# A change to a kernel

A Trainium2 kernel in raw Bass. Each change is traced through the code before it is run; then its result is given, and at the end why.

## The inputs

The reference program's inputs, by name, type and shape:

~~~text
L0_attn_hidden_states: float32 [8, 1024, 256]
L0_attn_norm_w: float32 [256]
L0_attn_norm_b: float32 [256]
L0_attn_in_proj_w: float32 [256, 1024]
L0_attn_conv_w: float32 [512, 4]
L0_attn_conv_b: float32 [512]
L0_attn_x_proj_w: float32 [512, 96]
L0_attn_dt_proj_w: float32 [64, 512]
L0_attn_dt_proj_b: float32 [512]
L0_attn_A_log: float32 [512, 16]
L0_attn_D_param: float32 [512]
L0_attn_out_proj_w: float32 [512, 256]
L0_ffn_w_gate: float32 [704, 256]
L0_ffn_w_up: float32 [704, 256]
L0_ffn_w_down: float32 [256, 704]
~~~

## The kernel

This version passes the check below. Parts that the changes do not touch are left out, as marked.

~~~python
from contextlib import ExitStack
import concourse.bass as bass
from concourse import mybir
ALU = mybir.AluOpType
ACT = mybir.ActivationFunctionType
AX_X = mybir.AxisListType.X
F32 = mybir.dt.float32
BF16 = mybir.dt.bfloat16
I32 = mybir.dt.int32
P = 128
EPS = 1e-5
QBLOCK = 16
MAGIC = 1.5 * 2.0**22
EXPONENT = 0x7F800000
BELOW_ONE = 1.0 - 2.0**-23
KNEE = 2.0**22 * 77.0 / 64.0
ROOT = (0.17 * 2.0**22) ** 0.5
def span(eng, step, first, last, body, base):
    lo = body
    rounds = (last - body - lo) // body
    for i in range(first, lo):
        step(i, base + i)
    with eng.Fori(0, rounds) as it:
        for j in range(body):
            step(lo + j, it * body + (base + lo + j))
    for i in range(lo + rounds * body, last):
        step(i, base + i)
def blocks(ap):
    return ap.rearrange("p (n b) -> p n b", b=QBLOCK)
def spread(ap):
    return ap.unsqueeze(2).to_broadcast([ap.shape[0], ap.shape[1], QBLOCK])
class Alloc:
    def __init__(self, nc, ctx, prefix):
        self.nc, self.ctx, self.prefix = nc, ctx, prefix
    def sb(self, name, shape, dt=F32):
        return self.ctx.enter_context(self.nc.sbuf_tensor(self.prefix + name, shape, dt))
    def ps(self, name, shape, dt=F32):
        return self.ctx.enter_context(self.nc.psum_tensor(self.prefix + "ps_" + name, shape, dt))
    def sem(self, name):
        return self.nc.alloc_semaphore(name=self.prefix + name)
CHUNKS = 4
SLOTS = 16
NCH = 8
NST = 16
TAPS = 4
RANK = 64
QT = 256
RING = 8
class MixerConstants:
    def __init__(self, a, D, DI, XP):
        KD = D // P
# ... lines 52 to 61 left out
        self.aneg = a.sb("a_neg", [P, DI // NCH])
# ... lines 63 to 72 left out
def prepare(nc, ctx, block, pst, w_gate, w_up, w_down, ident, wgu, wd, wgu_out, wd_out, stored, const, norm_w,
            norm_b, in_proj_w, conv_w, conv_b, x_proj_w, dt_proj_w, dt_proj_b, A_log, D_param, out_proj_w):
    F, D = w_gate.shape
    RG = 88
    NG = F // RG
    ND = D // P
    KD = -(-F // P)
    LASTK = F - (KD - 1) * P
    DI = conv_w.shape[0]
# ... lines 82 to 85 left out
    amax, scale, recip = ([a.sb(f"{name}{w}", [r.shape[0], r.shape[1] // QBLOCK]) for w, r in enumerate(raw)]
                          for name in ("amax", "scale", "recip"))
# ... lines 88 to 118 left out
    def _(sp):
        sp.dma_start(raw[0][:, :].rearrange("p (s d) -> p s d", s=NG),
                     w_gate.rearrange("(s p) d -> p s d", p=RG)).then_inc(loaded[0], 16)
        sp.dma_start(raw[1][:, :].rearrange("p (s d) -> p s d", s=NG),
                     w_up.rearrange("(s p) d -> p s d", p=RG)).then_inc(loaded[1], 16)
        sp.dma_start(raw[2][:, :].rearrange("p (s f) -> p s f", s=ND),
                     w_down.rearrange("(s p) f -> p s f", p=P)).then_inc(loaded[2], 16)
        loads = [(const.w_in[:, :, :], in_proj_w.rearrange("(k p) n -> p k n", p=P)),
                 (const.w_x[:, :, :], x_proj_w.rearrange("(c p) n -> p c n", p=P)),
                 (const.w_dt[:, :], dt_proj_w),
                 (const.w_out[:, :, :], out_proj_w.rearrange("(c p) n -> p c n", p=P)),
                 (const.cw[:, :, :], conv_w.rearrange("(c p) j -> p c j", p=P)),
                 (alog[:, :], A_log.rearrange("(g d) n -> g (d n)", d=NCH))]
        vectors = [(const.cb, conv_b), (const.dtb, dt_proj_b), (const.dpar, D_param),
                   (const.nw, norm_w), (const.nb, norm_b)]
        for to, of in loads:
            sp.dma_start(to, of).then_inc(mixer_loaded, 16)
        for to, of in vectors:
            for k in range(to.shape[1]):
                sp.dma_start(to[:, k:k + 1], of[k * P:(k + 1) * P].rearrange("(p a) -> p a", a=1))\
                  .then_inc(mixer_loaded, 16)
    @block.gpsimd
    def _(pool):
        nc.gpsimd.memset(ident[:, :], 0.0).then_inc(ident_zero, 1)
        pool.wait_ge(ident_zero, 1)
        nc.gpsimd.affine_select(out=ident[:, :], in_=ident[:, :], compare_op=ALU.not_equal, fill=1.0,
                                base=0, pattern=[[-1, P]], channel_multiplier=1).then_inc(ident_done, 1)
        G = nc.gpsimd
        def divide(w):
            pool.wait_ge(scales_done, w + 1)
            G.tensor_tensor(blocks(xn[w][:, :]), blocks(raw[w][:, :]), spread(recip[w][:, :]), ALU.mult)\
             .then_inc(divided, 1)
        divide(0)
        divide(1)
        steps = [0]
        def then(ins):
            steps[0] += 1
            ins.then_inc(const_step, 1)
            pool.wait_ge(const_step, steps[0])
        G.memset(const.mhalf[:, :], -0.5)
        G.memset(const.one_eps[:, :], 1.0 + EPS)
        G.memset(const.eps_sq[:, :], EPS * EPS)
        G.memset(const.minus[:, :], -1.0)
        G.memset(const.zeros[:, :, :], 0.0)
        G.memset(const.sel_bc[:, :, :], 0.0)
        G.memset(const.red[:, :, :, :], 0.0)
        then(G.memset(const.sel[:, :, :], 0.0))
        for i in range(4):
            for s in range(3):
                then(G.affine_select(out=const.sel[:, i, :].rearrange("p (n d) -> p n d", d=NCH),
                                     in_=const.sel[:, i, :].rearrange("p (n d) -> p n d", d=NCH),
                                     compare_op=ALU.not_equal, fill=1.0, base=-(32 * s + 8 * i),
                                     pattern=[[0, NST], [-1, NCH]], channel_multiplier=1))
        for wh in range(2):
            v = const.sel_bc[:, wh, :].rearrange("p (n d) -> p n d", d=NCH)
            then(G.affine_select(out=v, in_=v, compare_op=ALU.not_equal, fill=1.0,
                                 base=-(RANK + NST * wh), pattern=[[-1, NST], [0, NCH]], channel_multiplier=1))
        pool.wait_ge(red8_done, 1)
        for i in range(4):
            G.tensor_copy(const.red[:, i, i, :], red8[:, :])
        divide(2)
    @block.vector
    def _(dve):
        steps = [0]
        def then(ins):
            steps[0] += 1
            ins.then_inc(dve_step, 1)
            dve.wait_ge(dve_step, steps[0])
        def block_scales(w):
            m, s, r = amax[w], scale[w], recip[w]
            dve.wait_ge(loaded[w], 16)
            then(nc.vector.tensor_reduce(m[:, :], blocks(raw[w][:, :]), AX_X, ALU.max,
                                         apply_absolute_value=True))
            then(nc.vector.tensor_scalar(s[:, :], m[:, :], 1.0 / 6.0, 1e-12, ALU.mult, ALU.max))
            then(nc.vector.reciprocal(r[:, :], s[:, :]))
            nc.vector.tensor_scalar(r[:, :], r[:, :], BELOW_ONE, None, ALU.mult).then_inc(scales_done, 1)
        def to_grid(w):
            xs, es = xn[w][:, :], e[w][:, :]
            dve.wait_ge(divided, w + 1)
            then(nc.vector.tensor_scalar(es.bitcast(I32), xs.bitcast(I32), EXPONENT, None, ALU.bitwise_and))
            then(nc.vector.tensor_scalar(es, es, 1.0, None, ALU.max))
            then(nc.vector.scalar_tensor_tensor(xs, es, MAGIC, xs, ALU.mult, ALU.add))
            then(nc.vector.scalar_tensor_tensor(xs, es, MAGIC, xs, ALU.mult, ALU.subtract, reverse1=True))
            nc.vector.tensor_tensor(blocks(raw[w][:, :]), blocks(xs), spread(scale[w][:, :]), ALU.mult)\
              .then_inc(quantised, 1)
        block_scales(0)
        block_scales(1)
        to_grid(0)
        block_scales(2)
        dve.wait_ge(ident_done, 1)
        nc.vector.tensor_reduce(red8[:, :], ident[:, :].rearrange("p (n d) -> p d n", d=NCH), AX_X, ALU.add)\
          .then_inc(red8_done, 1)
        to_grid(1)
        to_grid(2)
    @block.tensor
    def _(pe):
        pe.wait_ge(ident_done, 1)
        for n, (w, src, rows, cols, dst) in enumerate(turns):
            pe.wait_ge(quantised, w + 1)
            if n >= 2:
                pe.wait_ge(kept, n - 1)
            nc.tensor.transpose(pst[0:cols, n % 2, 0:rows], src, ident[0:rows, 0:rows]).then_inc(turned, 1)
        pe.wait_ge(alog_sorted, 1)
        pe.wait_ge(kept, len(turns) - 1)
        nc.tensor.transpose(pst[:, len(turns) % 2, 0:DI // NCH], alog_nd[:, :], ident[0:DI // NCH, 0:DI // NCH])\
          .then_inc(alog_turned, 1)
    @block.scalar
    def _(act):
        for n, (w, src, rows, cols, dst) in enumerate(turns):
            if w == 1 and turns[n - 1][0] == 0:
                act.wait_ge(ident_done, 1)
                act.wait_ge(mixer_loaded, mixer_loads)
                nc.scalar.activation(alog_nd[:, :].rearrange("g (n d) -> g n d", d=NCH),
                                     alog[:, :].rearrange("g (d n) -> g n d", d=NCH), ACT.Copy)\
                  .then_inc(alog_sorted, 1)
                for c in range(CHUNKS):
                    nc.scalar.activation(const.d_diag[:, c, :], ident[:, :], ACT.Copy, scale=const.dpar[:, c:c + 1])
                    for t in range(TAPS):
                        nc.scalar.activation(const.conv_diag[:, c, t, :], ident[:, :], ACT.Copy,
                                             scale=const.cw[:, c, t:t + 1])
            act.wait_ge(turned, n + 1)
            nc.scalar.activation(dst, pst[0:cols, n % 2, 0:rows], ACT.Copy).then_inc(kept, 1)
        act.wait_ge(alog_turned, 1)
        nc.scalar.activation(const.aneg[:, :], pst[:, len(turns) % 2, 0:DI // NCH], ACT.Exp).then_inc(alog_exp, 1)
        act.wait_ge(alog_exp, 1)
        nc.scalar.activation(const.aneg[:, :], const.aneg[:, :], ACT.Copy, scale=-1.0)
        act.wait_ge(kept, len(turns))
        act.dma_start(wgu_out, wgu[:, :, :]).then_inc(stored, 16)
        act.dma_start(wd_out[:, 0:KD - 1, :], wd[:, 0:KD - 1, :]).then_inc(stored, 16)
        act.dma_start(wd_out[0:LASTK, KD - 1, :], wd[0:LASTK, KD - 1, :]).then_inc(stored, 16)
# ... lines 249 to 298 left out
def ffn(nc, ctx, block, ps_turned, call, sig, src, dst, ident, wgu, wd,
        prepared=None, stored=None, wgu_in=None, wd_in=None, dst_normed=None, const=None):
    T, D = src.shape[0] // (2 * P), src.shape[1]
    F = wgu.shape[2] // 2
    NX, NH = D // QBLOCK, F // QBLOCK
    KX, KH = D // P, -(-F // P)
    LASTK = F - (KH - 1) * P
# ... lines 306 to 340 left out
    LATE = 0 if dst_normed is None else 2
# ... lines 342 to 346 left out
    V = nc.vector
    def on(j, i, off):
        return j + off >= 0 and (not isinstance(i, int) or j + off < T)
    def load_count(t, tj):
        return 16 * (t // 8 + 1) if isinstance(t, int) else (t - tj % 8) * 2 + 16
    def store_count(t, tj, ring):
        return 16 * (t // ring + 1) if isinstance(t, int) else (t - tj % ring) * (16 // ring) + 16
    @block.sync
    def _(sp):
        def pair(dram, t):
            return dram[bass.ds(t * (2 * P), 2 * P), :].rearrange("(t p) d -> p t d", p=P)
        def step(j, i):
            if on(j, i, -2):
                sp.wait_ge(sig.y_done, i * 2 - 2)
            if on(j, i, 6):
                sp.dma_start(x[:, (j + 6) % 8, :, :], pair(src, i + (6 - base))).then_inc(sig.x_loaded[(j + 6) % 8], 16)
            if on(j, i, -2):
                sp.dma_start(pair(dst, i - (base + 2)), y[:, (j - 2) % 4, :, :]).then_inc(sig.y_stored[(j - 2) % 4], 16)
            if dst_normed is not None and on(j, i, -5):
                sp.wait_ge(sig.yn_done, i - 4)
                sp.dma_start(pair(dst_normed, i - (base + 5)), yn[:, (j - 5) % 2, :, :])                  .then_inc(sig.yn_stored[(j - 5) % 2], 16)
        step(-6, base - 6)
        step(-5, base - 5)
        if wgu_in is not None:
            sp.dma_start(wgu[:, :, :], wgu_in).then_inc(sig.w_loaded, 16)
            sp.dma_start(wd[:, 0:KH - 1, :], wd_in[:, 0:KH - 1, :]).then_inc(sig.w_loaded, 16)
            sp.dma_start(wd[0:LASTK, KH - 1, :], wd_in[0:LASTK, KH - 1, :]).then_inc(sig.w_loaded, 16)
        span(sp, step, -4, T + 2 + LATE * 3 // 2, 8, base)
        for r in range(4):
            sp.wait_ge(sig.y_stored[r], 16 * (T // 4) * (call + 1))
        if dst_normed is not None:
            for r in range(2):
                sp.wait_ge(sig.yn_stored[r], 16 * (T // 2))
        if stored is not None:
            sp.wait_ge(stored, 48)
    @block.vector
    def _(dve):
# ... lines 384 to 386 left out
        def gated(t, j, i):
            dve.wait_ge(sig.silu_done, i * 2 + (t + 1))
            if t == 0 and on(j, i, -2):
                dve.wait_ge(sig.hn_done, i - 1)
            V.tensor_tensor(h[:, j % 2, t * F:(t + 1) * F], sg[:, t, :], psG[:, F:2 * F], ALU.mult)\
             .then_inc(sig.h_done, 1)
        def result(t, j, i):
            dve.wait_ge(sig.down_done, i * 2 + (t - 3))
            if t == 0 and on(j, i, -6):
                dve.wait_ge(sig.y_stored[(j - 2) % 4], store_count(i - 6, j - 6, 4))
                if dst_normed is not None:
                    dve.wait_ge(sig.yn_done, i - 5)
            V.scalar_tensor_tensor(y[:, (j - 2) % 4, t, :], psD, 0.5, x[:, (j - 2) % 8, t, :],
                                   ALU.mult, ALU.add).then_inc(sig.y_done, 1)
        def step(j, i):
# ... lines 402 to 465 left out
            A = dst_normed is not None and on(j, i, -3)
# ... lines 467 to 491 left out
    def _(pool):
        G = nc.gpsimd
        def step(j, i):
            if on(j, i, 4):
                m, r, f = mv[:, j % 2, :, :], rstd[:, j % 2, :], shift[:, j % 2, :]
                pool.wait_ge(sig.mv_done, i + 5)
                G.tensor_tensor(m[:, :, 1], m[:, :, 1], eps[:, :], ALU.add).then_inc(sig.var_eps, 1)
                pool.wait_ge(sig.var_eps, i + 5)
                if on(j, i, 2):
                    pool.wait_ge(sig.xn_done, i + 3)
                G.tensor_tensor(r, m[:, :, 1], mhalf[:, :], ALU.pow).then_inc(sig.rstd_done, 1)
                pool.wait_ge(sig.rstd_done, i + 5)
                G.tensor_tensor(f, m[:, :, 0], r, ALU.mult).then_inc(sig.mean_scaled, 1)
                pool.wait_ge(sig.mean_scaled, i + 5)
                G.tensor_tensor(f, f, minus[:, :], ALU.mult).then_inc(sig.shift_done, 1)
            if on(j, i, -1):
                l2 = (j - 1) % 2
                pool.wait_ge(sig.hround_done, i)
                if on(j, i, -3):
                    pool.wait_ge(sig.h_turned, i * 2 - 4)
                G.tensor_tensor(blocks(hq[:, l2, :]), blocks(hn[:, l2, :]), spread(hs[:, (j - 1) % 4, :]),
                                ALU.mult).then_inc(sig.hq_done, 1)
            if on(j, i, 0):
                pool.wait_ge(sig.hr_done, i + 1)
                if on(j, i, -2):
                    pool.wait_ge(sig.hq_done, i - 1)
                G.tensor_tensor(blocks(hn[:, j % 2, :]), blocks(h[:, j % 2, :]), spread(hr[:, :]),
                                ALU.mult).then_inc(sig.hn_done, 1)
            if dst_normed is not None and on(j, i, -3):
                pool.wait_ge(sig.y_mv_done, i - 2)
                if on(j, i, -4):
                    pool.wait_ge(sig.yn_done, i - 3)
                G.tensor_tensor(yvar[:, :], ymv[:, :, 1], const.one_eps[:, :], ALU.mult).then_inc(sig.y_var_scaled, 1)
                pool.wait_ge(sig.y_var_scaled, i - 2)
                G.tensor_tensor(yvar[:, :], yvar[:, :], const.eps_sq[:, :], ALU.add).then_inc(sig.y_var_done, 1)
                pool.wait_ge(sig.y_var_done, i - 2)
                G.tensor_tensor(yrstd[:, :], yvar[:, :], const.mhalf[:, :], ALU.pow).then_inc(sig.y_rstd_done, 1)
                pool.wait_ge(sig.y_rstd_done, i - 2)
                G.tensor_tensor(yshift[:, :], ymv[:, :, 0], yrstd[:, :], ALU.mult).then_inc(sig.y_mean_scaled, 1)
                pool.wait_ge(sig.y_mean_scaled, i - 2)
                G.tensor_tensor(yshift[:, :], yshift[:, :], const.minus[:, :], ALU.mult).then_inc(sig.y_shift_done, 1)
        pool.wait_ge(sig.const_set, call + 1)
        span(pool, step, -4, T + 1 + LATE, 8, base)
    @block.scalar
    def _(act):
        A = nc.scalar
        def keep_h(t, j, i):
            act.wait_ge(sig.h_turned, i * 2 + (t - 3))
            if on(j, i, -3):
                act.wait_ge(sig.down_done, i * 2 + (t - 5))
            A.activation(hT[:, t, 0:(KH - 1) * P], psH[:, 0:(KH - 1) * P], ACT.Copy)
            A.activation(hT[0:LASTK, t, (KH - 1) * P:KH * P],
                         psH[0:LASTK, (KH - 1) * P:KH * P], ACT.Copy).then_inc(sig.hT_kept, 1)
        def keep_x(t, j, i):
            act.wait_ge(sig.x_turned, i * 2 + (t + 3))
            if t == 0 and on(j, i, -1):
                act.wait_ge(sig.gate_up_done, i * 2)
            A.activation(xT[:, (j + 1) % 2, t * D:(t + 1) * D], psX[t], ACT.Copy).then_inc(sig.xT_kept, 1)
        def silu(t, j, i):
            act.wait_ge(sig.gate_up_done, i * 2 + (t + 1))
            A.activation(sg[:, t, :], psG[:, 0:F], ACT.Silu).then_inc(sig.silu_done, 1)
        def step(j, i):
            if on(j, i, 1):
                act.wait_ge(sig.xt_done, i + 2)
                if on(j, i, 0):
                    act.wait_ge(sig.xround_done, i + 1)
                A.activation(xk[:, :], xt[:, :], ACT.Square, scale=ROOT).then_inc(sig.xk_done, 1)
            if on(j, i, -2):
                keep_h(0, j, i)
            if on(j, i, 0):
                silu(0, j, i)
            if on(j, i, -1):
                act.wait_ge(sig.hn_done, i)
                if on(j, i, -2):
                    act.wait_ge(sig.hround_done, i - 1)
                A.activation(hk[:, :], hn[:, (j - 1) % 2, :], ACT.Square, scale=ROOT).then_inc(sig.hk_done, 1)
            if on(j, i, 3):
                s2 = (j + 3) % 2
# ... lines 570 to 584 left out
            if on(j, i, 2):
                act.wait_ge(sig.xrc_done, i + 3)
                A.activation(xr[:, :], xr[:, :], ACT.Copy, scale=BELOW_ONE).then_inc(sig.xr_done, 1)
            if on(j, i, 0):
                act.wait_ge(sig.hrc_done, i + 1)
                A.activation(hr[:, :], hr[:, :], ACT.Copy, scale=BELOW_ONE).then_inc(sig.hr_done, 1)
            if dst_normed is not None and on(j, i, -4):
                act.wait_ge(sig.y_shift_done, i - 3)
# ... lines 593 to 600 left out
    def _(pe):
        M = nc.tensor.matmul
# ... lines 603 to 618 left out
        def turn_h(t, j, i):
            if t == 0:
                pe.wait_ge(sig.hq_done, i - 1)
            if t == 1 or on(j, i, -3):
                pe.wait_ge(sig.hT_kept, i * 2 + (t - 4))
            if t == 0 and on(j, i, 0):
                pe.wait_ge(sig.xT_kept, i * 2 + 2)
            for k in range(KH):
                c = min(P, F - k * P)
                ins = nc.tensor.transpose(psH[0:c, k * P:(k + 1) * P],
                                          hq[:, j % 2, t * F + k * P:t * F + k * P + c], ident[:, :])
            ins.then_inc(sig.h_turned, 1)
        def turn_x(t, j, i):
            if t == 0:
                pe.wait_ge(sig.xq_done, i + 2)
                if on(j, i, -2):
                    pe.wait_ge(sig.y_done, i * 2 - 3)
            elif on(j, i, -2):
                pe.wait_ge(sig.hT_kept, i * 2 - 2)
            for k in range(KX):
                n = t * KX + k
                ins = nc.tensor.transpose(psX[t][:, k * P:(k + 1) * P], xq[:, (j + 1) % 2, n * P:(n + 1) * P],
                                          ident[:, :])
            ins.then_inc(sig.x_turned, 1)
        def down(t, j, i):
            pe.wait_ge(sig.hT_kept, i * 2 + (t - 3))
            if on(j, i, -3) or (t == 1 and on(j, i, -2)):
                pe.wait_ge(sig.y_done, i * 2 + (t - 4))
            if t == 1 and on(j, i, 1):
                pe.wait_ge(sig.xT_kept, i * 2 + 3)
            for k in range(KH):
                c = min(P, F - k * P)
                ins = M(psD, hT[0:c, t, k * P:(k + 1) * P], wd[0:c, k, :],
                        start=(k == 0), stop=(k == KH - 1))
            ins.then_inc(sig.down_done, 1)
# ... lines 654 to 668 left out
JOBS = [(0, "D", 2), (0, "D", 3), (1, "Z", 0), (2, "Z", 1), (4, "T", 0), (5, "P", 0), (6, "P", 1), (8, "O", 0),
# ... lines 670 to 676 left out
PER_BATCH = {"T": 4, "P": 8, "C": 16, "X": 4, "B": 4, "D": 8, "Z": 8, "O": 4}
SILU_SLOTS = {13: 0, 26: 1, 37: 2, 45: 3}
LOAD_SLOTS = {0: (0, 1), 6: (2,), 15: (3,)}
LOG, ADD, SCALE = 2, 3, 4
CAST1, REST1, CAST2, CAST3 = 6, 7, 8, 9
SPREAD = 6
RES_SLOT = 50
SPREADS = 8
LATER = (0, 0, 0, 1)
STORE_SLOTS = {slot + 1: k for slot, kind, k in JOBS if kind == "O"}
GATE = 4
LEAD = 2
QUAD = 6
def round_jobs(r, n_batches, full):
    out = []
    for slot, kind, k in JOBS:
        rel = {"O": -1, "Z": 0}.get(kind, 1)
        if kind == "D" and k >= 2:
            rel = 0
        if not full:
            b = r + rel
            if b < 0 or b >= n_batches:
                continue
        out.append((slot, kind, rel, k))
    return out
def mixer(nc, src, src_normed, dst, ident, B, const):
    N, D = src.shape
    L = N // B
    DI = CHUNKS * P
    XP = const.w_x.shape[2]
    KD = D // P
    SEL = 3 * 32
    with ExitStack() as ctx:
# ... lines 710 to 713 left out
        bc = a.sb("bc", [P, 2, 2, L])
# ... lines 715 to 718 left out
        du = a.sb("delta_u", [P, L])
        parts = a.sb("parts", [P, 3, L], BF16)
        stack = a.sb("stack", [SEL, 2, 4, L], BF16)
        da = a.sb("decay", [P, SPREADS, L])
        w = a.sb("scan", [P, RING, L])
        xres = a.sb("x_residual", [P, 4, 2, D])
        ps_du = a.ps("du", [P, 2, 1024])
        ps_y = a.ps("y", [P, 1024])
        ps_job = a.ps("job", [P, 2, 512])
        delta_dram = nc.dram_tensor("delta_rows", [2, DI, L], F32, kind="Internal").ap()
        S = a.sem
        x_in = [S("x_in0"), S("x_in1")]
        made = {k: S("made_" + k) for k in "TPCXBDZO"}
        taken = {k: S("taken_" + k) for k in "TPCXBDZO"}
        hist = S("conv_history")
        silu_u = S("silu_u")
        log_done = S("log_done")
        exp_abs = S("exp_abs")
        delta_done = S("delta_done")
        du_done = S("du_done")
        cast1, rest1, cast2, cast3 = S("cast1_du"), S("rest1_du"), S("cast2_du"), S("cast3_du")
        stacked = [S(f"stacked_du{p}") for p in range(2)]
        delta_kept = S("delta_kept")
        spread_in = [S(f"delta_spread{k}") for k in range(SPREADS)]
        rep_du = S("rep_du")
        exp_done, dbu_done, scan_done, hc_done = S("exp_done"), S("dbu_done"), S("scan_done"), S("hc_done")
        y_made, yg_done = S("y_made"), S("gate_done")
        res_in, out_stored = [S(f"res_in{k}") for k in range(4)], [S(f"out_stored{k}") for k in range(4)]
        block = ctx.enter_context(nc.Block())
        def rounds(eng, program):
            for r in range(-1, B + 1):
                program(r, r, False)
        def job_list(r, full):
            before = []
            if r > -1:
                before = [(s, k, rel - 1, n) for s, k, rel, n in round_jobs(r - 1, B, False)]
            mine = round_jobs(r, B, full)
            both = before + mine
            start = len(before)
            assert start % 2 == 0
            return [(s, k, rel, n, (m % 2), both[start + m - 2][1:] if start + m >= 2 else None)
                    for m, (s, k, rel, n) in enumerate(mine)]
        def nth(kind, b, n):
            return b * PER_BATCH[kind] + (n + 1)
        def core(r, full):
            return full or 0 <= r < B
        def ahead(r, R, slot, by):
            return (r, R, slot + by) if slot + by < 64 else (r + 1, R + 1, slot + by - 64)
        def chunk_turn(b, cc):
            return b * 2 + (cc // 2 if cc % 2 == 0 else (cc + 1) // 2)
        def chunk(b, c):
            return b * CHUNKS + (c + 1)
        @block.sync
        def _(sy):
            def load_tokens(b, q, first):
                if not first:
                    sy.wait_ge(made["T"], b * 4 + (q - 1))
                sy.dma_start(xtok[:, q % 2, :, :],
                             src_normed[bass.ds(b * L + q * QT, QT), :].rearrange("(t p) d -> p t d", p=P))\
                  .then_inc(x_in[q % 2], 16)
            def restack(r, c, s):
                sy.wait_ge([cast1, cast2, cast3][s], chunk(r, c))
                for q in range(4):
                    sy.dma_start(stack[32 * s:32 * s + 32, c % 2, q, :], parts[32 * q:32 * q + 32, s, :])\
                      .then_inc(stacked[c % 2], 16)
            def keep_delta(b, par, c):
                sy.wait_ge(delta_done, chunk(b, c))
                sy.dma_start(delta_dram[par, c * P:(c + 1) * P, :], delta[:, :]).then_inc(delta_kept, 16)
            def spread_delta(r, R, slot):
                c, s = divmod(slot, SLOTS)
                n = R * 64 + (slot + 1)
                if s == 0:
                    sy.wait_ge(delta_kept, 16 * chunk(R, c))
                elif slot >= SPREADS or r > 0:
                    sy.wait_ge(scan_done, n - SPREADS + (1 if s == SLOTS - 1 else 0))
                row = c * P + 32 * (s % 4) + 8 * (s // 4)
                sy.dma_start(da[:, slot % SPREADS, :],
                             delta_dram[r % 2, row:row + NCH, :].unsqueeze(0).to_broadcast([NST, NCH, L]))\
                  .then_inc(spread_in[slot % SPREADS], 16)
            def program(r, R, full):
                for slot in range(64):
                    if full or r + 1 < B:
                        for q in LOAD_SLOTS.get(slot, ()):
                            load_tokens(R + 1, q, r == -1 and q < 2)
                    c, s = divmod(slot, SLOTS)
                    if (c < 3 and core(r, full)) or (c == 3 and (full or r + 1 < B)):
                        b, rb, cc = (R, r, c + 1) if c < 3 else (R + 1, r + 1, 0)
                        if s - LATER[c] == SCALE:
                            keep_delta(b, rb % 2, cc)
                        for part, when in enumerate((CAST1, CAST2, CAST3)):
                            if s - LATER[c] == when:
                                restack(b, cc, part)
                    rr, R2, at = ahead(r, R, slot, SPREAD)
                    if core(rr, full):
                        spread_delta(rr, R2, at)
            rounds(sy, program)
            for k in range(4):
                sy.wait_ge(out_stored[k], 16 * B)
        @block.gpsimd
        def _(pool):
            G = nc.gpsimd
            def program(r, R, full):
                nxt = full or r + 1 < B
                for slot in range(64):
                    c, s = divmod(slot, SLOTS)
                    if core(r, full):
                        pool.wait_ge(scan_done, R * 64 + (slot + 1))
                        wt = w[:, slot % RING, :]
                        G.tensor_tensor(wt, wt, bc[:, r % 2, 1, :], ALU.mult).then_inc(hc_done, 1)
                    b, cc = (R, c + 1) if c < 3 else (R + 1, 0)
                    par = (r if c < 3 else r + 1) % 2
                    if (c < 3 and core(r, full)) or (c == 3 and nxt):
                        n = chunk(b, cc)
                        if s - LATER[c] == ADD:
                            pool.wait_ge(log_done, n)
                            G.tensor_tensor(delta[:, :], delta[:, :], du[:, :], ALU.add).then_inc(delta_done, 1)
                        if s - LATER[c] == SCALE:
                            pool.wait_ge(delta_done, n)
                            pool.wait_ge(silu_u, b * 4 + 4)
                            G.tensor_tensor(du[:, :], delta[:, :], u[:, par, cc, :], ALU.mult).then_inc(du_done, 1)
                        if s - LATER[c] == REST1:
                            pool.wait_ge(cast1, n)
                            G.tensor_tensor(du[:, :], du[:, :], parts[:, 0, :], ALU.subtract).then_inc(rest1, 1)
                        if s - LATER[c] == CAST3:
                            pool.wait_ge(cast2, n)
                            G.tensor_tensor(parts[:, 2, :], du[:, :], parts[:, 1, :], ALU.subtract)\
                             .then_inc(cast3, 1)
            rounds(pool, program)
        @block.scalar
        def _(act):
            A = nc.scalar
            def take(r, full, R, kind, rel, n, bank):
                b = R + rel
                par = (r + rel) % 2
                job = ps_job[:, bank, :]
                done = nth(kind, b, n)
                if kind != "Z":
                    act.wait_ge(made[kind], done)
                if kind == "T":
                    q = n
                    if not (isinstance(b, int) and b < 2) and q == 0:
                        act.wait_ge(made["Z"], (b - 1) * 8)
                    for k in range(KD):
                        ins = A.activation(hnT[:, par, k, q * QT:(q + 1) * QT], job[:, k * QT:(k + 1) * QT],
                                           ACT.Identity, bias=const.nb[:, k:k + 1], scale=const.nw[:, k:k + 1])
                    ins.then_inc(taken[kind], 1)
                elif kind == "P":
                    q, h = divmod(n, 2)
                    if h == 0 and q > 0:
                        act.wait_ge(made["C"], b * 16 + 4 * q)
                        A.activation(xin[:, :, 0:TAPS - 1], xin[:, :, QT:QT + TAPS - 1], ACT.Copy).then_inc(hist, 1)
                        act.wait_ge(hist, b * 3 + q)
                    elif h == 0:
                        if not (isinstance(b, int) and b == 0):
                            act.wait_ge(made["C"], b * 16)
                        A.activation(xin[:, :, 0:TAPS - 1], const.zeros[:, :, :], ACT.Copy)
                    A.activation(xin[:, 2 * h:2 * h + 2, TAPS - 1:], job.rearrange("p (c t) -> p c t", c=2),
                                 ACT.Copy).then_inc(taken[kind], 1)
                elif kind == "C":
                    q, c = divmod(n, 4)
                    if c == 0 and not (isinstance(b, int) and b < 2):
                        act.wait_ge(made["O"], (b - 2) * 4 + (q + 1))
                    A.activation(u[:, par, c, q * QT:(q + 1) * QT], job[:, 0:QT], ACT.Identity,
                                 bias=const.cb[:, c:c + 1]).then_inc(taken[kind], 1)
                elif kind == "X":
                    A.activation(xp[:, par, n * QT:(n + 1) * QT], job[0:XP, 0:QT], ACT.Copy).then_inc(taken[kind], 1)
                elif kind == "B":
                    which, h = divmod(n, 2)
                    A.activation(bc[:, par, which, h * 512:(h + 1) * 512], job, ACT.Copy).then_inc(taken[kind], 1)
                elif kind == "D":
                    c, h = divmod(n, 2)
                    if h == 0 and not (isinstance(b, int) and b * CHUNKS + c == 0):
                        act.wait_ge(delta_kept, 16 * (b * CHUNKS + c))
                        act.wait_ge(cast3, b * CHUNKS + c)
                    A.activation(delta[:, h * 512:(h + 1) * 512], job, ACT.Relu, bias=const.dtb[:, c:c + 1])
                    A.activation(du[:, h * 512:(h + 1) * 512], job, ACT.Abs, bias=const.dtb[:, c:c + 1])\
                     .then_inc(taken[kind], 1)
                elif kind == "Z":
                    c, h = divmod(n, 2)
                    act.wait_ge(made[kind], done)
                    if h == 0 and not (isinstance(b, int) and b * CHUNKS + c < 2):
                        act.wait_ge(yg_done, b * CHUNKS + (c - 1))
                    A.activation(zs[:, c % 2, h * 512:(h + 1) * 512], job, ACT.Silu).then_inc(taken[kind], 1)
            def load_residual(r, R, k):
                if r > 0:
                    act.wait_ge(out_stored[k], 16 * R)
                act.dma_start(xres[:, k, :, :],
                             src[bass.ds(R * L + k * QT, QT), :].rearrange("(t p) d -> p t d", p=P))\
                  .then_inc(res_in[k], 16)
            def program(r, R, full):
                nxt = full or r + 1 < B
                jobs = job_list(r, full)
                for slot in range(64):
                    c, s = divmod(slot, SLOTS)
                    for sl, kind, rel, n, bank, _ in jobs:
                        if sl == slot and kind not in "OZ":
                            take(r, full, R, kind, rel, n, bank)
                    rr, R2, at = ahead(r, R, slot, LEAD)
                    if core(rr, full):
                        act.wait_ge(spread_in[at % SPREADS], 16 * (R2 * (64 // SPREADS) + (at // SPREADS + 1)))
                        c2, s2 = divmod(at, SLOTS)
                        qi = 16 * c2 + 4 * (s2 % 4) + s2 // 4
                        A.activation(da[:, at % SPREADS, :], da[:, at % SPREADS, :], ACT.Exp,
                                     scale=const.aneg[:, qi:qi + 1]).then_inc(exp_done, 1)
                    if (full or r >= 1) and slot in STORE_SLOTS:
                        k = STORE_SLOTS[slot]
                        act.wait_ge(taken["O"], nth("O", R - 1, k))
                        act.dma_start(dst[bass.ds((R - 1) * L + k * QT, QT), :]
                                      .rearrange("(t p) d -> p t d", p=P),
                                      xres[:, k, :, :]).then_inc(out_stored[k], 16)
                    if core(r, full) and RES_SLOT <= slot < RES_SLOT + 4:
                        load_residual(r, R, slot - RES_SLOT)
                    b, cc = (R, c + 1) if c < 3 else (R + 1, 0)
                    if (c < 3 and core(r, full)) or (c == 3 and nxt):
                        n = chunk(b, cc)
                        if s - LATER[c] == LOG:
                            act.wait_ge(taken["D"], n * 2)
                            A.activation(du[:, :], du[:, :], ACT.Exp, scale=-1.0).then_inc(exp_abs, 1)
                            act.wait_ge(exp_abs, n)
                            A.activation(du[:, :], du[:, :], ACT.Ln, bias=1.0).then_inc(log_done, 1)
                        if s - LATER[c] == CAST1:
                            act.wait_ge(du_done, n)
                            if full or r > -1:
                                act.wait_ge(stacked[(cc + 1) % 2], 16 * 12 * chunk_turn(b, cc))
                            A.activation(parts[:, 0, :], du[:, :], ACT.Copy).then_inc(cast1, 1)
                        if s - LATER[c] == CAST2:
                            act.wait_ge(rest1, n)
                            A.activation(parts[:, 1, :], du[:, :], ACT.Copy).then_inc(cast2, 1)
                    if any(k == "Z" and sl == slot and n % 2 for sl, k, _, n, _, _ in jobs):
                        for sl, kind, rel, n, bank, _ in jobs:
                            if kind == "Z" and sl in (slot, slot - 1):
                                take(r, full, R, kind, rel, n, bank)
                    for sl, kind, rel, n, bank, _ in jobs:
                        if kind == "O" and sl == slot:
                            act.wait_ge(made["O"], nth("O", R - 1, n))
                            A.activation(xres[:, n, :, :], ps_job[:, bank, :].rearrange("p (t d) -> p t d", t=2),
                                         ACT.Copy).then_inc(taken["O"], 1)
                    if nxt and slot in SILU_SLOTS:
                        q = SILU_SLOTS[slot]
                        act.wait_ge(taken["C"], (R + 1) * 16 + 4 * (q + 1))
                        v = u[:, (r + 1) % 2, :, q * QT:(q + 1) * QT]
                        A.activation(v, v, ACT.Silu).then_inc(silu_u, 1)
            rounds(act, program)
        @block.vector
        def _(dve):
            V = nc.vector
            def scan(r, R, slot):
                n = R * 64 + (slot + 1)
                dve.wait_ge(exp_done, n)
                dve.wait_ge(dbu_done, n)
                if slot >= 8 or r > 0:
                    dve.wait_ge(y_made, R * 16 + (slot - 8) // 4 + 1)
                V.tensor_tensor_scan(w[:, slot % RING, :], da[:, slot % SPREADS, :], ps_du[:, slot % 2, :], 0.0,
                                     ALU.mult, ALU.add).then_inc(scan_done, 1)
            def program(r, R, full):
                nxt = full or r + 1 < B
                for slot in range(64):
                    c, s = divmod(slot, SLOTS)
                    if core(r, full):
                        n = R * 64 + (slot + 1)
                        dve.wait_ge(rep_du, n)
                        if slot == 0:
                            dve.wait_ge(taken["B"], (R + 1) * 4)
                        V.tensor_tensor(ps_du[:, slot % 2, :], ps_du[:, slot % 2, :], bc[:, r % 2, 0, :], ALU.mult)\
                         .then_inc(dbu_done, 1)
                    gated = core(r, full) if c > 0 else (full or r >= 1)
                    b, cc = (R, c - 1) if c > 0 else (R - 1, 3)
                    par = (r if c > 0 else r - 1) % 2
                    if s == GATE and gated:
                        dve.wait_ge(y_made, chunk(b, cc) * 4)
                        dve.wait_ge(taken["Z"], chunk(b, cc) * 2)
                        V.tensor_tensor(u[:, par, cc, :], ps_y[:, :], zs[:, cc % 2, :], ALU.mult).then_inc(yg_done, 1)
                    if core(r, full):
                        scan(r, R, slot)
            rounds(dve, program)
        @block.tensor
        def _(pe):
            M = nc.tensor.matmul
            def make(r, R, kind, rel, n, bank):
# ... lines 998 to 1006 left out
                elif kind == "P":
                    q, h = divmod(n, 2)
                    pe.wait_ge(taken["T"], b * 4 + (q + 1))
                    for c in range(2):
                        for k in range(KD):
# ... lines 1012 to 1014 left out
                elif kind == "C":
                    q, c = divmod(n, 4)
                    pe.wait_ge(taken["P"], b * 8 + (2 * q + 2))
                    for t in range(TAPS):
                        ins = M(job[:, 0:QT], const.conv_diag[:, c, t, :], xin[:, c, t:t + QT],
# ... lines 1020 to 1025 left out
                elif kind == "B":
                    which, h = divmod(n, 2)
                    pe.wait_ge(taken["X"], b * 4 + 4)
                    ins = M(job, const.sel_bc[RANK:RANK + 2 * NST, which, :],
                            xp[RANK:RANK + 2 * NST, par, h * 512:(h + 1) * 512], start=True, stop=True)
                elif kind == "D":
                    c, h = divmod(n, 2)
                    pe.wait_ge(taken["X"], b * 4 + 4)
                    ins = M(job, const.w_dt[:, c * P:(c + 1) * P], xp[0:RANK, par, h * 512:(h + 1) * 512],
                            start=True, stop=True)
                elif kind == "Z":
                    c, h = divmod(n, 2)
                    pe.wait_ge(taken["T"], b * 4 + 4)
                    for k in range(KD):
                        ins = M(job, const.w_in[:, k, DI + c * P:DI + (c + 1) * P],
# ... lines 1041 to 1050 left out
            def sum_quad(r, R, m, h):
# ... lines 1052 to 1059 left out
                            w[:, (4 * m + q) % RING, h * 512:(h + 1) * 512],
                            start=(i == 0), stop=False, skip_group_check=True)
                if i == 3:
                    ins = M(y, const.d_diag[:, c, :], u[:, r % 2, c, h * 512:(h + 1) * 512],
                            start=False, stop=True, skip_group_check=True)
                if h == 1:
                    ins.then_inc(y_made, 1)
            def replicate(r, R, slot):
                c, s = divmod(slot, SLOTS)
                i, q = divmod(s, 4)
                if s == 0:
                    pe.wait_ge(stacked[c % 2], 16 * 12 * (R * 2 + (c // 2 + 1)))
                if slot > 1 or r > 0:
                    pe.wait_ge(scan_done, R * 64 + (slot - 1))
                for h in range(2):
                    ins = M(ps_du[:, slot % 2, h * 512:(h + 1) * 512], const.sel[0:SEL, i, :],
                            stack[:, c % 2, q, h * 512:(h + 1) * 512], start=True, stop=True)
                ins.then_inc(rep_du, 1)
            def program(r, R, full):
                jobs = job_list(r, full)
                for slot in range(64):
                    c, s = divmod(slot, SLOTS)
                    if slot == 0 and core(r, full):
                        replicate(r, R, 0)
                    if slot < 63 and core(r, full):
                        replicate(r, R, slot + 1)
                    for h in range(2):
                        m, late = divmod(slot - QUAD - h, 4)
                        if late == 0 and m >= 0 and core(r, full):
                            sum_quad(r, R, m, h)
                        if slot == QUAD + h - 4 and (full or r >= 1):
                            sum_quad(r - 1, R - 1, 15, h)
                    for sl, kind, rel, n, bank, prev in jobs:
                        if sl == slot:
                            if prev is not None:
                                pk, prel, pn = prev
                                pe.wait_ge(taken[pk], nth(pk, R + prel, pn))
                            make(r, R, kind, rel, n, bank)
            rounds(pe, program)
def macaron_kernel(nc, hidden, norm_w, norm_b, in_proj_w, conv_w, conv_b, x_proj_w, dt_proj_w, dt_proj_b,
                   A_log, D_param, out_proj_w, w_gate, w_up, w_down, out):
    B, L, D = hidden.shape
    F = w_gate.shape[0]
    tokens = hidden.rearrange("b l d -> (b l) d")
    result = out.rearrange("b l d -> (b l) d")
    after_ffn1 = nc.dram_tensor("after_ffn1", [B * L, D], F32, kind="Internal").ap()
    normed = nc.dram_tensor("normed_ffn1", [B * L, D], F32, kind="Internal").ap()
    after_mixer = nc.dram_tensor("after_mixer", [B * L, D], F32, kind="Internal").ap()
    with ExitStack() as ctx:
        a = Alloc(nc, ctx, "")
        ident = a.sb("ident", [P, P])
        const = MixerConstants(Alloc(nc, ctx, "mix_"), D, conv_w.shape[0], x_proj_w.shape[1])
        sig = FfnSignals(Alloc(nc, ctx, "ffn_"))
        shapes = [P, D // P, 2 * F], [P, -(-F // P), D]
        wgu_fp4 = nc.dram_tensor("w_gate_up_fp4", shapes[0], F32, kind="Internal").ap()
        wd_fp4 = nc.dram_tensor("w_down_fp4", shapes[1], F32, kind="Internal").ap()
# ... lines 1116 to 1132 left out
_INS = ["L0_attn_hidden_states", "L0_attn_norm_w", "L0_attn_norm_b", "L0_attn_in_proj_w", "L0_attn_conv_w",
        "L0_attn_conv_b", "L0_attn_x_proj_w", "L0_attn_dt_proj_w", "L0_attn_dt_proj_b", "L0_attn_A_log",
        "L0_attn_D_param", "L0_attn_out_proj_w", "L0_ffn_w_gate", "L0_ffn_w_up", "L0_ffn_w_down"]
def kernel(**inputs):
# ... lines 1137 to 1143 left out
    for name in _INS:
        a = _np.ascontiguousarray(inputs[name])
        arrays[f"in_{name}_dram"] = a
        args.append(nc.dram_tensor(f"in_{name}_dram", a.shape, _mybir.dt.from_np(a.dtype), kind="ExternalInput").ap())
    shape = inputs["L0_attn_hidden_states"].shape
    args.append(nc.dram_tensor("out_0_dram", shape, _mybir.dt.float32, kind="ExternalOutput").ap())
# ... lines 1150 to 1153 left out
~~~

## The check

Each version is built for the chip and then run in the instruction-level simulator with its race detector on. The run must end, and the outputs must be finite and agree with the reference within bounds. A version can fail by a data race, a semaphore race, a deadlock, NaN or inf, wrong values, a read of memory that it has not written, or a refusal by the build. The simulator fills memory that was never written with NaN and refuses most reads of bytes that still belong to an earlier tile.

## Change 1, to the kernel above

~~~diff
--- before.py
+++ after.py
@@ -686,6 +686,8 @@
 STORE_SLOTS = {slot + 1: k for slot, kind, k in JOBS if kind == "O"}
 GATE = 4
 LEAD = 2
+POOL_SLOTS = (3, 15)
+POOL_ROWS = 96
 QUAD = 6
 def round_jobs(r, n_batches, full):
     out = []
@@ -726,6 +728,7 @@
         ps_y = a.ps("y", [P, 1024])
         ps_job = a.ps("job", [P, 2, 512])
         delta_dram = nc.dram_tensor("delta_rows", [2, DI, L], F32, kind="Internal").ap()
+        du_dram = nc.dram_tensor("delta_u_rows", [2, P - POOL_ROWS, L], F32, kind="Internal").ap()
         S = a.sem
         x_in = [S("x_in0"), S("x_in1")]
         made = {k: S("made_" + k) for k in "TPCXBDZO"}
@@ -743,6 +746,7 @@
         rep_du = S("rep_du")
         exp_done, dbu_done, scan_done, hc_done = S("exp_done"), S("dbu_done"), S("scan_done"), S("hc_done")
         y_made, yg_done = S("y_made"), S("gate_done")
+        du_kept, du_spread, pool_dbu = S("delta_u_kept"), S("delta_u_spread"), S("pool_dbu")
         res_in, out_stored = [S(f"res_in{k}") for k in range(4)], [S(f"out_stored{k}") for k in range(4)]
         block = ctx.enter_context(nc.Block())
         def rounds(eng, program):
@@ -768,6 +772,9 @@
             return b * 2 + (cc // 2 if cc % 2 == 0 else (cc + 1) // 2)
         def chunk(b, c):
             return b * CHUNKS + (c + 1)
+        def by_pool(R, slot):
+            c, s = divmod(slot, SLOTS)
+            return (R * CHUNKS + c) * len(POOL_SLOTS) + sum(t <= s for t in POOL_SLOTS)
         @block.sync
         def _(sy):
             def load_tokens(b, q, first):
@@ -784,6 +791,18 @@
             def keep_delta(b, par, c):
                 sy.wait_ge(delta_done, chunk(b, c))
                 sy.dma_start(delta_dram[par, c * P:(c + 1) * P, :], delta[:, :]).then_inc(delta_kept, 16)
+            def keep_du(b, c):
+                sy.wait_ge(du_done, chunk(b, c))
+                sy.dma_start(du_dram[c % 2, :, :], du[POOL_ROWS:P, :]).then_inc(du_kept, 16)
+            def spread_du(r, R, slot):
+                c, s = divmod(slot, SLOTS)
+                sy.wait_ge(du_kept, 16 * chunk(R, c))
+                if slot >= RING or r > 0:
+                    sy.wait_ge(y_made, R * 16 + (slot - RING) // 4 + 1)
+                row = 32 * (s % 4) + 8 * (s // 4) - POOL_ROWS
+                sy.dma_start(w[:, slot % RING, :],
+                             du_dram[c % 2, row:row + NCH, :].unsqueeze(0).to_broadcast([NST, NCH, L]))\
+                  .then_inc(du_spread, 16)
             def spread_delta(r, R, slot):
                 c, s = divmod(slot, SLOTS)
                 n = R * 64 + (slot + 1)
@@ -805,12 +824,16 @@
                         b, rb, cc = (R, r, c + 1) if c < 3 else (R + 1, r + 1, 0)
                         if s - LATER[c] == SCALE:
                             keep_delta(b, rb % 2, cc)
+                        if s - LATER[c] == SCALE + 1:
+                            keep_du(b, cc)
                         for part, when in enumerate((CAST1, CAST2, CAST3)):
                             if s - LATER[c] == when:
                                 restack(b, cc, part)
                     rr, R2, at = ahead(r, R, slot, SPREAD)
                     if core(rr, full):
                         spread_delta(rr, R2, at)
+                    if core(r, full) and s + 3 in POOL_SLOTS:
+                        spread_du(r, R, slot + 3)
             rounds(sy, program)
             for k in range(4):
                 sy.wait_ge(out_stored[k], 16 * B)
@@ -821,6 +844,13 @@
                 nxt = full or r + 1 < B
                 for slot in range(64):
                     c, s = divmod(slot, SLOTS)
+                    if core(r, full) and s + 2 in POOL_SLOTS:
+                        n = by_pool(R, slot + 2)
+                        pool.wait_ge(du_spread, 16 * n)
+                        if slot + 2 < SLOTS:
+                            pool.wait_ge(taken["B"], (R + 1) * 4)
+                        wt = w[:, (slot + 2) % RING, :]
+                        G.tensor_tensor(wt, wt, bc[:, r % 2, 0, :], ALU.mult).then_inc(pool_dbu, 1)
                     if core(r, full):
                         pool.wait_ge(scan_done, R * 64 + (slot + 1))
                         wt = w[:, slot % RING, :]
@@ -838,6 +868,7 @@
                             G.tensor_tensor(du[:, :], delta[:, :], u[:, par, cc, :], ALU.mult).then_inc(du_done, 1)
                         if s - LATER[c] == REST1:
                             pool.wait_ge(cast1, n)
+                            pool.wait_ge(du_kept, 16 * n)
                             G.tensor_tensor(du[:, :], du[:, :], parts[:, 0, :], ALU.subtract).then_inc(rest1, 1)
                         if s - LATER[c] == CAST3:
                             pool.wait_ge(cast2, n)
@@ -905,6 +936,14 @@
                 act.dma_start(xres[:, k, :, :],
                              src[bass.ds(R * L + k * QT, QT), :].rearrange("(t p) d -> p t d", p=P))\
                   .then_inc(res_in[k], 16)
+            def decay(r, R, at, c, s):
+                act.wait_ge(spread_in[at % SPREADS], 16 * (R * (64 // SPREADS) + (at // SPREADS + 1)))
+                qi = 16 * c + 4 * (s % 4) + s // 4
+                to = da[:, at % SPREADS, :]
+                if s in POOL_SLOTS:
+                    act.wait_ge(scan_done, R * 64 + (at - 1))
+                    to = ps_du[:, at % 2, :]
+                A.activation(to, da[:, at % SPREADS, :], ACT.Exp, scale=const.aneg[:, qi:qi + 1]).then_inc(exp_done, 1)
             def program(r, R, full):
                 nxt = full or r + 1 < B
                 jobs = job_list(r, full)
@@ -913,13 +952,11 @@
                     for sl, kind, rel, n, bank, _ in jobs:
                         if sl == slot and kind not in "OZ":
                             take(r, full, R, kind, rel, n, bank)
-                    rr, R2, at = ahead(r, R, slot, LEAD)
-                    if core(rr, full):
-                        act.wait_ge(spread_in[at % SPREADS], 16 * (R2 * (64 // SPREADS) + (at // SPREADS + 1)))
+                    for by in (LEAD - 1, LEAD):
+                        rr, R2, at = ahead(r, R, slot, by)
                         c2, s2 = divmod(at, SLOTS)
-                        qi = 16 * c2 + 4 * (s2 % 4) + s2 // 4
-                        A.activation(da[:, at % SPREADS, :], da[:, at % SPREADS, :], ACT.Exp,
-                                     scale=const.aneg[:, qi:qi + 1]).then_inc(exp_done, 1)
+                        if core(rr, full) and by == (LEAD - 1 if s2 in POOL_SLOTS else LEAD):
+                            decay(rr, R2, at, c2, s2)
                     if (full or r >= 1) and slot in STORE_SLOTS:
                         k = STORE_SLOTS[slot]
                         act.wait_ge(taken["O"], nth("O", R - 1, k))
@@ -965,18 +1002,23 @@
             def scan(r, R, slot):
                 n = R * 64 + (slot + 1)
                 dve.wait_ge(exp_done, n)
-                dve.wait_ge(dbu_done, n)
-                if slot >= 8 or r > 0:
-                    dve.wait_ge(y_made, R * 16 + (slot - 8) // 4 + 1)
-                V.tensor_tensor_scan(w[:, slot % RING, :], da[:, slot % SPREADS, :], ps_du[:, slot % 2, :], 0.0,
-                                     ALU.mult, ALU.add).then_inc(scan_done, 1)
+                if slot % SLOTS in POOL_SLOTS:
+                    dve.wait_ge(pool_dbu, by_pool(R, slot))
+                    state = w[:, slot % RING, :]
+                    V.tensor_tensor_scan(state, ps_du[:, slot % 2, :], state, 0.0, ALU.mult, ALU.add)\
+                     .then_inc(scan_done, 1)
+                else:
+                    dve.wait_ge(dbu_done, n - by_pool(R, slot))
+                    if slot >= 8 or r > 0:
+                        dve.wait_ge(y_made, R * 16 + (slot - 8) // 4 + 1)
+                    V.tensor_tensor_scan(w[:, slot % RING, :], da[:, slot % SPREADS, :], ps_du[:, slot % 2, :], 0.0,
+                                         ALU.mult, ALU.add).then_inc(scan_done, 1)
             def program(r, R, full):
                 nxt = full or r + 1 < B
                 for slot in range(64):
                     c, s = divmod(slot, SLOTS)
-                    if core(r, full):
-                        n = R * 64 + (slot + 1)
-                        dve.wait_ge(rep_du, n)
+                    if core(r, full) and s not in POOL_SLOTS:
+                        dve.wait_ge(rep_du, R * 64 + (slot + 1) - by_pool(R, slot))
                         if slot == 0:
                             dve.wait_ge(taken["B"], (R + 1) * 4)
                         V.tensor_tensor(ps_du[:, slot % 2, :], ps_du[:, slot % 2, :], bc[:, r % 2, 0, :], ALU.mult)\
@@ -1066,6 +1108,8 @@
                     ins.then_inc(y_made, 1)
             def replicate(r, R, slot):
                 c, s = divmod(slot, SLOTS)
+                if s in POOL_SLOTS:
+                    return
                 i, q = divmod(s, 4)
                 if s == 0:
                     pe.wait_ge(stacked[c % 2], 16 * 12 * (R * 2 + (c // 2 + 1)))
~~~

### Trace

1. The hunks, in order.
 - Constants: `POOL_SLOTS = (3, 15)`, `POOL_ROWS = 96`.
 - New DRAM `du_dram` [2, 32, L]; new semaphores `du_kept`, `du_spread`, `pool_dbu`, one of each; helper `by_pool`.
 - Sync: `keep_du` (du rows 96..127 to `du_dram[c % 2]`), `spread_du` (8 rows broadcast into `w[:, slot % RING, :]`), and their calls at SCALE+1 and at `s + 3 in POOL_SLOTS`.
 - Pool: multiplies that `w` slot by `bc[.., 0, ..]` two slots ahead; REST1 also waits on `du_kept`.
 - Act: `decay`; for pool slots it runs one slot ahead and writes `ps_du[:, at % 2, :]`.
 - Vector: pool slots scan from `ps_du` and `w` in place; `dbu_done` and `rep_du` counts shrink by `by_pool`.
 - PE: `replicate` returns for pool slots.

2. Counts. `by_pool(0, 2)` = 0, `by_pool(0, 3)` = 1, slot 15 gives 2, slot 19 gives 3. At slot 4 vector waits `rep_du` >= 5 - 1 = 4, and the replicates are slots 0, 1, 2, 4: four. At slot 63 of round 0 `by_pool` is 8, and slot 62 waits 63 - 7 = 56 = 62 - 6, since slots 0..62 hold 7 pool slots. The counts agree.

3. Shapes. Slot 3: row = 32·3 + 0 - 96 = 0. Slot 15: 96 + 24 - 96 = 24, ending at 32. Slots 19, 31, ..., 63 repeat these rows with `c % 2`. All lie inside the 32 rows, and the broadcast [NST, NCH, L] has the same order as `spread_delta`'s. The scan has one PSUM and one SBUF tensor input, within the one-PSUM-input rule for VectorE. The Pool multiply touches only SBUF.

4. Does `decay` keep exp order? Act slot 1: at = 2 is not taken at by = 1, and at = 3 is not taken at by = 2. Act slot 2: by = 1 does slot 3, by = 2 does slot 4. So `exp_done` rises 0, 1, 2, 3, 4. Slot 62 does 63 and then slot 0 of the next round. In order.

5. Could Act's write of `ps_du` half 1 collide? For slot 3 it waits `scan_done` >= 2, so scan 1, the last user of half 1, is over. Replicate 3 and multiply 3 are gone. Replicate 5 waits `scan_done` >= 4, hence scan 3. Each half is 4 KiB, two whole banks, so slot 2's work in half 0 lies in other banks. Both pool slots are odd, and `exp_done` orders the scan after the write. `da[3]` is refilled by slot 11 after `scan_done` >= 4, and scan 3 itself waited for exp 3.

6. Who still uses `w` when `spread_du` writes it? Slot 15 takes ring 7, last used by slot 7, quad 1; the wait is `y_made` >= 7 // 4 + 1 = 2. Slot 19 takes ring 3, slot 11, quad 2; the wait is 3. Slot 3 in a later round waits R·16 - 1, covering slots 56..59. The dropped vector `y_made` wait is thus carried by sync, then `du_spread`, then `pool_dbu`. Pool reads `bc` after `taken["B"]` at slots 1 and 13 of each round.

7. `du` and `du_dram`. REST1, the first overwrite of `du`, now waits `du_kept` >= 16·n. `keep_du` n+1 needs `du_done` n+1, which follows REST1 n through `cast3` and the next D take; `du_kept` therefore has one DMA in flight. `du_dram[0]` is rewritten for chunk 2 at sync slot 21; sync slot 20 waited `scan_done` for slot 26: 27 - 8 = 19, so scan 15 and its spread are past.

8. Deadlock? Sync slot 12 waits `y_made` 2, made at PE slot 11, which needs scans 0..10; their `da` spreads were issued by sync slot 4. Sync slot 16 waits `y_made` 3, PE slot 15, where replicate 16 needs scans 0..14. Sync slot 5 waits `du_done` from Pool slot 4, needing scan 4, whose spread is out. Act slot 14 waits `scan_done` 14; exp 14 was issued earlier. No cycle appears in the printed lines.

9. `du_spread`: one semaphore for all these DMAs, with `pool.wait_ge(du_spread, 16 * n)`. Can two be in flight? The Trainium skill's DMA page says that a DMA's 16 increments come from engines finishing independently, and that two DMAs sharing a semaphore let a wait for the first pass on the second's early increments. First pair in a chunk: slot 3 (issued at sync slot 0) and slot 15 (sync slot 12). Before the latter, `y_made` >= 2 implies quad 0 summed, hence scan 3, hence `pool_dbu` 1, hence `du_spread` >= 16. Ordered.

10. Next pair: slot 15 (sync slot 12) and slot 19 (sync slot 16). What stands between them on sync?
 - `spread_delta` at sync slot 16 is for slot 22 and waits `scan_done` >= 23 - 8 = 15: scans 0..14.
 - `spread_du` 19 waits `du_kept` for chunk 1, met long before, and `y_made` >= 11 // 4 + 1 = 3: slots 8..11.
 - At slots 12..15 there is no cast or keep; `load_tokens` at 15 waits for `made["T"]`, whose job slot is left out, but in the last batch there is no such load.

 Scan 15 is the first vector instruction that needs `pool_dbu` 2, and nothing above requires `scan_done` 16.

11. Could another path imply that Pool's wait for 32 has passed? That wait sits at Pool slot 13, before the C multiply of slot 13. Scan 14 waits only `exp_done`, `dbu_done` and `y_made` 2, not `hc_done` 14. `y_made` 3 sums slots 8..11; its wait lines in `sum_quad` are left out, but those slots' products are made by Pool slot 11. Replicate 16 needs chunk 1 stacked, whose last Pool part is at slot 9. Decay 15 on Act waits scans only. So slot 19's DMA can be issued while slot 15's is still landing and Pool waits for 32.

12. Consequence: slot 19's early engine increments can fill the count to 32 while part of slot 15's rows is missing. Pool could then read `w` ring 7 under the DMA's write. The same queue does not help: the skill states that completion is not FIFO per issuing engine. The pair 63 and next-round 3 is alike: `scan_done` >= R·64 + 7 - 8 = R·64 - 1 covers slot 62 only, and `y_made` R·16 - 1 stops at slot 59. By contrast `spread_in` has one semaphore per da slot.

13. Weighing. Bank use, ring reuse, counts, DRAM reuse and progress close with quoted waits. One fault remains: `du_spread` is shared by two DMAs that nothing orders, at every chunk boundary within a batch. Its data race is a consequence of the same mixed count, so the semaphore race should be reported first. The residual doubt is whether the usual lead time, in which slot 15 lands early, hides it from the detector, or whether an unseen `sum_quad` wait orders it. The forecast is a semaphore race.

Verdict before the run: it fails with a semaphore race (chance of passing: 17 in 100).

### Result

The version failed with a semaphore race.

~~~text
SemaphoreRace: SP (I-5520) increments semaphore 223:mix_delta_u_spread from 32 to 48 and is not ordered after Pool (I-7356)'s wait for it >= 32, which can be met by SP (I-5507) (incremented it to 32) and also by this update: on hardware the wait may pass after either.
~~~

## Trying a fix

Trace steps 9 to 12 found this. The message's `mix_delta_u_spread` is `du_spread`: 16 to 32 is slot 15's DMA, 32 to 48 is slot 19's, and the wait for 32 is Pool's before the multiply for slot 15. `spread_du` must wait for the preceding `pool_dbu`, which also orders the 63 to 3 pair.

~~~diff
--- before.py
+++ after.py
@@ -800,4 +800,5 @@
                 if slot >= RING or r > 0:
                     sy.wait_ge(y_made, R * 16 + (slot - RING) // 4 + 1)
+                    sy.wait_ge(pool_dbu, by_pool(R, slot) - 1)
                 row = 32 * (s % 4) + 8 * (s // 4) - POOL_ROWS
                 sy.dma_start(w[:, slot % RING, :],
~~~

Pool raises `pool_dbu` only after its wait on `du_spread`, so each later spread's increments follow that wait; the first spread has no predecessor and skips the branch. The new risk is a deadlock: sync slot 16 now needs Pool's multiply at slot 13, hence scan 12, whose decay spread left at sync slot 6. The same distance holds at the round boundary. No semaphore or memory is added. A fault hidden behind the first one is the main doubt. Chance of passing: 85 in 100.

The patched version passed the check.

The run confirms that the shared count was the fault and that the added wait brings no deadlock in the check; the patched version was not run on a chip. It cures the fault, since every later spread now follows Pool's wait for the preceding one. What it gives up is the overlap of slot 19's DMA with slot 15's, and sync's later DMAs queue behind the same wait. The 63 to 3 pair was not tested alone.

## Why change 1 failed

The deciding rule is that, for DMA increments that the waiter does not yet know to have landed, a wait for a count is safe only if a later increment, which it did not count, is ordered after the wait or after the increments that it counted. The DMA page of the Trainium skill gives the ground: engines finish independently, so a partly landed DMA and its successor can fill one count together. A chip would be exposed: Pool could multiply a `w` slot whose rows have not all landed.

Before the change no DMA wrote `w`, so these lines had no such count; the only broadcast stream, `spread_in`, had one semaphore per `da` slot.

The trace in hindsight. Steps 10 and 11 decided it, finding that nothing before sync slot 16's DMA requires scan 15 or Pool's wait for 32. One slip, in step 11: "Decay 15 on Act waits scans only". `decay` first waits `spread_in[at % SPREADS]`, then `scan_done` >= 14; neither depends on Pool's wait, so the finding stands. Steps 9 to 11 lean partly on `sum_quad`, whose waits are left out, and step 10 on an unprinted job slot for `made["T"]`. The failing run settles the doubt whether either ordered the pair or early landing hid it. Step 12's second pair, slots 63 and next-round 3, is not named by the message; in the patched version the same added wait orders it.

To carry over. When a change adds a DMA stream with one completion semaphore, find for each DMA what orders its issue after the wait for the previous count, or after all the increments which that wait counts, checking the closest-spaced pair (here slots 15 and 19, across a chunk boundary). If nothing does either, add such a wait before the issue or give in-flight DMAs separate semaphores.
